# A change to a kernel

A Trainium2 kernel in raw Bass. Each change is traced through the code before it is run; then its result is given, and at the end why.

## The inputs

The reference program's inputs, by name, type and shape:

~~~text
L0_attn_X: float32 [32, 256, 128]
L0_attn_Wq: float32 [128, 64]
L0_attn_Wk: float32 [128, 64]
L0_attn_Wv: float32 [128, 128]
L0_ffn_classifier_weight: float32 [40, 128]
L0_ffn_e_score_correction_bias: float32 [40]
L0_ffn_gate_up_proj: float32 [40, 128, 128]
L0_ffn_down_proj: float32 [32, 128, 64]
L1_attn_xk: float32 [4, 128, 128]
L1_attn_xv: float32 [4, 128, 128]
L1_attn_time_decay: float32 [128, 1]
L1_attn_time_first: float32 [128, 1]
L1_attn_time_mix_k: float32 [1, 1, 128]
L1_attn_time_mix_v: float32 [1, 1, 128]
L1_attn_time_mix_r: float32 [1, 1, 128]
L1_attn_Wk: float32 [128, 128]
L1_attn_Wv: float32 [128, 128]
L1_attn_Wr: float32 [128, 128]
L1_attn_Wo: float32 [128, 128]
L1_ffn_q_w: float32 [128, 128]
L1_ffn_k_w: float32 [128, 128]
L1_ffn_v_w: float32 [128, 128]
L1_ffn_out_w: float32 [128, 128]
L1_ffn_gate_w: float32 [128, 128]
L1_ffn_gate_b: float32 [128]
L1_ffn_scale_w: float32 [16, 8]
L1_ffn_n1_g: float32 [128]
L1_ffn_n1_b: float32 [128]
L1_ffn_n2_g: float32 [128]
L1_ffn_n2_b: float32 [128]
L1_ffn_moe_gate_w: float32 [128, 8]
L1_ffn_moe_gate_b: float32 [8]
L1_ffn_w1: float32 [8, 128, 256]
L1_ffn_b1: float32 [8, 256]
L1_ffn_ln_g: float32 [8, 256]
L1_ffn_ln_b: float32 [8, 256]
L1_ffn_w2: float32 [8, 256, 128]
L1_ffn_b2: float32 [8, 128]
L1_ffn_res_scale: float32 [8]
~~~

## The kernel

This version passes the check below. Parts that the changes do not touch are left out, as marked.

~~~python
from contextlib import ExitStack, contextmanager
import concourse.bass as bass
from concourse import mybir
F32 = mybir.dt.float32
F32R = mybir.dt.float32r
BF16 = mybir.dt.bfloat16
I32 = mybir.dt.int32
U32 = mybir.dt.uint32
ALU = mybir.AluOpType
ACT = mybir.ActivationFunctionType
AX = mybir.AxisListType
P = 128
# ... lines 13 to 18 left out
def after(eng, sem, count):
    if isinstance(count, int) and count <= 0:
        return
    eng.wait_ge(sem, count)
# ... lines 23 to 28 left out
class Chain:
    def __init__(self, eng, sem, per, turn=None):
        self.eng, self.sem, self.per, self.turn = eng, sem, per, turn
# ... lines 32 to 39 left out
    def step_apart(self, ins):
        self.step(ins)
        self.eng.sem_inc(self.turn, 1)
# ... lines 43 to 84 left out
class Core:
    def __init__(self, nc, ctx, tiles):
# ... lines 87 to 89 left out
        self.X = sb("X", [P, tiles, D])
        self.stats = sb("stats", [P, tiles, 6])
        self.mean = sb("mean", [P, tiles, 1])
        self.rstd = sb("rstd", [P, tiles, 1])
        self.ident = sb("ident", [P, P])
        self.identb = sb("identb", [P, P], BF16)
def norm_phase(nc, K, name):
    with ExitStack() as c:
# ... lines 98 to 102 left out
        def _(v):
            ch = Chain(v, s["norm_chain"], MOMENT_STEPS + RSQRT_STEPS)
            ch.begin(0)
            st = [K.stats[:, :, i:i + 1] for i in range(6)]
# ... lines 107 to 109 left out
class FfnWeights:
    def __init__(self, nc, K, c, cls_w, down):
        ET, H = cls_w.shape
        ER, _, I = down.shape
        pairs = ER // 2
        sb = lambda nm, s, dt=F32: c.enter_context(nc.sbuf_tensor(nm, s, dt))
        K.ER, K.ET, K.I, K.pairs = ER, ET, I, pairs
        K.wg = [sb(f"wg{k}", [P, ER, I], F32R) for k in "hl"]
        K.wu = [sb(f"wu{k}", [P, ER, I], F32R) for k in "hl"]
        K.wd = sb("wd", [P, pairs, D])
        K.wc = sb("wc", [P, ET])
        K.bias = sb("cls_bias", [P, ET])
def prologue(nc, K, T, W):
    x_dram = T["L0_attn_X"]
    cls_w, cls_b, gate_up, down = (T[f"L0_ffn_{k}"] for k in ("classifier_weight", "e_score_correction_bias", "gate_up_proj", "down_proj"))
    ER, ET, I, pairs, H = K.ER, K.ET, K.I, K.pairs, D
    E, F = W.E, W.F
    T0 = K.tiles * P
    with ExitStack() as c:
# ... lines 129 to 134 left out
        ps = [c.enter_context(nc.psum_tensor(f"ps_w{i}", [P, 4, P], F32)) for i in range(2)]
# ... lines 136 to 147 left out
        def _(sp):
# ... lines 149 to 154 left out
            for i in range(loads):
                sp.dma_start(K.X[:, i * per:(i + 1) * per, :], xs[:, i * per:(i + 1) * per, :]).then_inc(s[f"x_loaded{i}"], 16)
# ... lines 157 to 165 left out
        def _(pool):
            pool.memset(ones[:], 1.0).then_inc(s["ones_set"], 1)
            pool.wait_ge(s["ones_set"], 1)
            pool.affine_select(out=K.ident[:], in_=ones[:], compare_op=ALU.is_equal, fill=0.0, base=0,
                               pattern=[[-1, P]], channel_multiplier=1).then_inc(s["ident_set"], 1)
            pool.wait_ge(s["ident_set"], 1)
            pool.tensor_copy(K.identb[:], K.ident[:])
# ... lines 173 to 193 left out
        def _(pe):
            pe.wait_ge(s["ident_set"], 1)
            for j in range(jobs):
# ... lines 197 to 206 left out
                for i in range(4):
                    if j < ER // 4:
                        m = pe.transpose(ps[j % 2][:, i, :], raw_gu[:, 4 * j + i, :], K.ident[:])
                    elif j < jobs - 1:
                        p = 4 * (j - ER // 4) + i
                        m = pe.transpose(ps[j % 2][:, i, :], raw_d[:, 2 * p:2 * p + 2, :].rearrange("p e f -> p (e f)"), K.ident[:])
                    elif i == 0:
                        m = pe.transpose(ps[j % 2][:, 0, 0:ET], raw_c[:], K.ident[0:ET, 0:ET])
# ... lines 215 to 222 left out
        def _(act):
            act.dma_start(raw_d[:], down.rearrange("e d f -> d e f")).then_inc(s["d_loaded"], 16)
            act.dma_start(K.bias[:], cls_b.rearrange("(a e) -> a e", a=1).to_broadcast([P, ET])).then_inc(s["b_loaded"], 16)
            for j in range(jobs - 1):
                act.wait_ge(s["turned"], j + 1)
                for to, frm in places(0, j):
                    m = act.copy(to, frm)
                m.then_inc(s["high_ready"], 1)
        @block.vector
        def _(v):
# ... lines 233 to 254 left out
            for i in range(loads):
                v.wait_ge(s[f"x_loaded{i}"], 16)
                for t in range(i * per, (i + 1) * per):
                    v.bn_stats(K.stats[:, t, :], K.X[:, t, :])
def l0_ffn(nc, K, name):
    ER, ET, pairs = K.ER, K.ET, K.pairs
    G = 4
    N = G * P
# ... lines 263 to 268 left out
    with ExitStack() as c:
        sb = lambda nm, s, dt=F32: c.enter_context(nc.sbuf_tensor(f"{nm}_{name}", s, dt))
        ps = lambda nm, s, dt=F32: c.enter_context(nc.psum_tensor(f"{nm}_{name}", s, dt))
# ... lines 272 to 275 left out
        wT = sb("wT", [ER, N])
# ... lines 277 to 284 left out
        gated = [sb(f"gated{i}", [P, N]) for i in range(2)]
# ... lines 286 to 290 left out
        s = c.enter_context(semaphores(nc, name, (
# ... lines 292 to 294 left out
            "outT_ready", "out_turned", "y_ready", "out_read", "route_chain", "out_chain", "turn",
# ... lines 296 to 298 left out
        def _(sp):
            for t in range(-1, n):
# ... lines 301 to 307 left out
                if t + 1 < n:
                    sp.wait_ge(s["wT_ready"], t + 2)
                    sp.dma_start(wrow[(t + 1) % 2], wT[:]).then_inc(s["w_stored"], 16)
# ... lines 311 to 321 left out
        def _(pe):
# ... lines 323 to 326 left out
            def body(t, par, prev, cur, nxt):
                for p in range(pairs):
# ... lines 329 to 345 left out
                    if nxt and p == 1:
                        pe.wait_ge(s["xn_ready"], t + 2)
                        after(pe, s["out_read"], t - 1)
                        for j in range(G):
                            m = pe.transpose(pm[:, j * P:(j + 1) * P], xn[1 - par][:, j, :], K.ident[:])
# ... lines 351 to 357 left out
                    if prev and p == 5:
                        pe.wait_ge(s["outT_ready"], t)
                        after(pe, s["logits_read"], t + 2 if nxt else 0)
                        for j in range(G):
                            m = pe.transpose(pm[:, j * P:(j + 1) * P], outT[:, j * P:(j + 1) * P], K.ident[:])
                        m.then_inc(s["out_turned"], 1)
                    if nxt and p == TURN_W:
                        pe.wait_ge(s["w_ready"], t + 2)
                        after(pe, s["out_read"], t if prev else 0)
                        for j in range(G):
                            m = pe.transpose(pm[0:ER, j * P:(j + 1) * P], w[:, j, 0:ER], K.ident[:])
# ... lines 369 to 375 left out
        def _(act):
            def body(t, par, prev, cur, nxt):
                for p in range(pairs):
                    if prev and p == LAG:
                        act.wait_ge(s["down_done"], t * pairs)
                        after(act, s["out_turned"], t - 1)
                        act.copy(outT[:], po[:]).then_inc(s["outT_ready"], 1)
# ... lines 383 to 387 left out
                    if nxt and p == 2:
                        act.wait_ge(s["xn_turned"], t + 2)
                        act.copy(xTh[1 - par][:], pm[:])
                        act.copy(xT[1 - par][:], pm[:]).then_inc(s["xT_ready"], 1)
# ... lines 392 to 394 left out
                    if nxt and p == TURN_W + 1:
                        act.wait_ge(s["w_turned"], t + 2)
                        after(act, s["w_stored"], 16 * (t + 1))
                        act.copy(wT[:], pm[0:ER, :]).then_inc(s["wT_ready"], 1)
            slots(act, n, body)
        @block.vector
        def _(v):
            route = Chain(v, s["route_chain"], 7, s["turn"])
            out = Chain(v, s["out_chain"], 2, s["turn"])
            v.memset(biased[:], BIG).then_inc(s["pad_set"], 1)
            v.wait_ge(s["pad_set"], 1)
            def gate(t, p):
# ... lines 407 to 409 left out
                v.tensor_tensor(gated[p % 2][:], silu[p % 2][:], pu[p % 2][:], ALU.mult).then_inc(s["gated_done"], 1)
            def weigh(t, p):
# ... lines 412 to 415 left out
                v.tensor_tensor(hid[p % HB][:], gated[p % 2][:], wide[p % WIDE][:], ALU.mult).then_inc(s["hid_done"], 1)
# ... lines 417 to 428 left out
            def write(t):
                out.step_apart(v.scalar_tensor_tensor(K.X[:, bass.ds(t * G, G), :], ysum[:], 0.5 * SCALE,
                                                      K.X[:, bass.ds(t * G, G), :], ALU.mult, ALU.add))
            def new_stats(t):
                for j in range(G):
                    m = v.bn_stats(K.stats[:, t * G + j, :], K.X[:, t * G + j, :])
                out.step(m)
                out.end()
            def norm(t, par):
                for j in range(G):
                    m = v.tensor_scalar(xn[par][:, j, :], K.X[:, t * G + j, :], K.mean[:, t * G + j, :],
                                        K.rstd[:, t * G + j, :], ALU.subtract, ALU.mult)
                m.then_inc(s["xn_ready"], 1)
            def center(t):
# ... lines 443 to 445 left out
                route.step(v.tensor_reduce(rmax[:], pl, AX.X, ALU.max))
                v.tensor_tensor(logit[:], pl, rmax[:, :, None].to_broadcast([P, G, ET]),
                                ALU.subtract).then_inc(s["logits_read"], 1)
            def softmax(t):
                v.wait_ge(s["exp_done"], t + 1)
                route.step(v.tensor_reduce(rsum[:], expd[:], AX.X, ALU.add))
# ... lines 452 to 464 left out
            def zero_weight(t, par):
                v.wait_ge(s["w_ready"], t + 1)
                v.sem_inc(s["turn"], 1)
                v.tensor_reduce(zero_w[par][:], w[:, :, ER:ET], AX.X, ALU.add).then_inc(s["zero_ready"], 1)
# ... lines 469 to 498 left out
def l0_attention(nc, K, wq_d, wk_d, wv_d, seq, name):
    DQ = wq_d.shape[1]
    R = seq // P
# ... lines 502 to 504 left out
    with ExitStack() as c:
        sb = lambda nm, s, dt=F32: c.enter_context(nc.sbuf_tensor(f"{nm}_{name}", s, dt))
        ps = lambda nm, s, dt=F32: c.enter_context(nc.psum_tensor(f"{nm}_{name}", s, dt))
# ... lines 508 to 515 left out
        pS, pT, pO = ps("pS", [P, W]), ps("pT", [P, W]), ps("pO", [P, R, D])
        s = c.enter_context(semaphores(nc, name, (
            "w_loaded", "mask_zero", "mask_set", "wq_scaled", "xn_ready", "xn_turned", "xT_ready", "qk_done", "v_done", "qk_ready",
            "v_ready", "scores_done", "masked", "max_ready", "exp_done", "probs_turned", "probsT_ready",
            "out_done", "inv_ready", "x_written", "turn")))
# ... lines 521 to 535 left out
        def _(pe):
            def body(t, par, prev, cur, nxt, pre):
# ... lines 538 to 543 left out
                if prev:
                    pe.wait_ge(s["exp_done"], t)
                    after(pe, s["probsT_ready"], t - 1)
                    for j in range(W // P):
                        m = pe.transpose(pT[:, j * P:(j + 1) * P], probs[:, j * P:(j + 1) * P], K.ident[:])
                    m.then_inc(s["probs_turned"], 1)
                if pre:
                    pe.wait_ge(s["xn_ready"], t + 3)
                    after(pe, s["xT_ready"], t + 2)
                    for j in range(R):
                        m = pe.transpose(px[:, j * P:(j + 1) * P], xn[:, j, :], K.ident[:])
                    m.then_inc(s["xn_turned"], 1)
                if prev:
                    pe.wait_ge(s["probsT_ready"], t)
                    pe.wait_ge(s["v_ready"], t)
                    after(pe, s["x_written"], t - 1)
                    pe.matmul(pO[:, 0, :], probsT[:, 0:P], val[1 - par][:, 0, :], start=True, stop=True)
                    pe.matmul(pO[:, 1, :], probsT[:, P:2 * P], val[1 - par][:, 0, :], start=True, stop=False)
                    pe.matmul(pO[:, 1, :], probsT[:, 2 * P:W], val[1 - par][:, 1, :], start=False,
                              stop=True).then_inc(s["out_done"], 1)
# ... lines 564 to 577 left out
        def _(act):
            def body(t, par, prev, cur, nxt, pre):
                if prev:
                    act.wait_ge(s["probs_turned"], t)
                    after(act, s["out_done"], t - 1)
                    act.copy(probsT[:], pT[:]).then_inc(s["probsT_ready"], 1)
                if pre:
                    act.wait_ge(s["xn_turned"], t + 3)
                    after(act, s["v_done"], t + 1)
                    act.copy(xT[par][:], px[:]).then_inc(s["xT_ready"], 1)
                if cur:
                    act.wait_ge(s["max_ready"], t + 1)
                    after(act, s["probs_turned"], t)
                    after(act, s["inv_ready"], t - 1)
                    act.activation(probs[:, 0:P], sc[:, 0:P], ACT.Exp, bias=nmax[:, 0:1], accum_out=sums[par][:, 0:1])
                    act.activation(probs[:, P:W], sc[:, P:W], ACT.Exp, bias=nmax[:, 1:2],
                                   accum_out=sums[par][:, 1:2]).then_inc(s["exp_done"], 1)
                if nxt:
                    act.wait_ge(s["qk_done"], t + 2)
                    after(act, s["scores_done"], t + 1)
                    act.copy(qk[:], pqk[:]).then_inc(s["qk_ready"], 1)
            slots(act, n, body, ahead=2)
        @block.vector
        def _(v):
            v.wait_ge(s["w_loaded"], 48)
            v.tensor_scalar(wq[:], wq[:], float(DQ) ** -0.5, None, ALU.mult).then_inc(s["wq_scaled"], 1)
            v.wait_ge(s["mask_set"], 1)
            def body(t, par, prev, cur, nxt, pre):
                if pre:
                    after(v, s["xn_turned"], t + 2)
                    for j in range(R):
                        i = (t + 2) * R + j
                        m = v.tensor_scalar(xn[:, j, :], K.X[:, i, :], K.mean[:, i, :], K.rstd[:, i, :],
                                            ALU.subtract, ALU.mult)
                    m.then_inc(s["xn_ready"], 1)
                if cur:
                    v.wait_ge(s["scores_done"], t + 1)
                    after(v, s["exp_done"], t)
                    v.tensor_tensor(sc[:], pS[:], mask[:], ALU.add).then_inc(s["masked"], 1)
                    v.wait_ge(s["masked"], t + 1)
                    v.tensor_reduce(nmax[:, 0:1], sc[:, 0:P], AX.X, ALU.max, negate=True)
                    v.tensor_reduce(nmax[:, 1:2], sc[:, P:W], AX.X, ALU.max, negate=True).then_inc(s["max_ready"], 1)
                if prev:
                    v.wait_ge(s["exp_done"], t)
                    after(v, s["x_written"], t - 1)
                    v.reciprocal(rinv[:], sums[1 - par][:]).then_inc(s["inv_ready"], 1)
                    v.wait_ge(s["inv_ready"], t)
                    v.wait_ge(s["out_done"], t)
                    for j in range(R):
                        i = (t - 1) * R + j
                        m = v.scalar_tensor_tensor(K.X[:, i, :], pO[:, j, :], rinv[:, j:j + 1], K.X[:, i, :], ALU.mult, ALU.add)
                    m.then_inc(s["x_written"], 1)
                    v.wait_ge(s["x_written"], t)
                    v.sem_inc(s["turn"], 1)
                    for j in range(R):
                        v.bn_stats(K.stats[:, (t - 1) * R + j, :], K.X[:, (t - 1) * R + j, :])
                if nxt:
                    v.wait_ge(s["v_done"], t + 2)
                    after(v, s["out_done"], t)
                    v.tensor_copy(val[1 - par][:], pv[:]).then_inc(s["v_ready"], 1)
            slots(v, n, body, ahead=2)
def rwkv(nc, K, T, seq, name):
    R = seq // P
    n = K.tiles // R
    CLAMP, KEPS = 60.0, 1e-8
    with ExitStack() as c:
        sb = lambda nm, s, dt=F32: c.enter_context(nc.sbuf_tensor(f"{nm}_{name}", s, dt))
        ps = lambda nm, s, dt=F32: c.enter_context(nc.psum_tensor(f"{nm}_{name}", s, dt))
        raw = sb("raw", [P, 4, P])
        wT = sb("wT", [P, 4, P])
        mix, omix = sb("mix", [P, 3]), sb("omix", [P, 3])
        tdec, first, decay = sb("tdec", [P, 1]), sb("first", [P, 1]), sb("decay", [P, 1])
        decays = sb("decays", [P, seq])
        xn = sb("xn", [P, R, D])
        xs = [sb(f"xs{i}", [P, seq + 1]) for i in range(2)]
        wnow, wbefore = sb("wnow", [P, 3, P]), sb("wbefore", [P, 3, P])
        kmin, kv = sb("kmin", [P, seq]), sb("kv", [P, seq])
        kc, th, o = ([sb(f"{k}{i}", [P, seq]) for i in range(2)] for k in ("kc", "th", "o"))
        sk, skv = sb("sk", [P, seq + 1]), sb("skv", [P, seq + 1])
        den, num = sb("den", [P, seq]), sb("num", [P, seq])
        gated = [sb(f"gated{i}", [P, seq]) for i in range(2)]
        inv1, inv2, near = sb("inv1", [P, P]), sb("inv2", [P, P]), sb("near", [P, P])
        denk = [sb(f"denk{i}", [P, seq]) for i in range(2)]
        keps, nmean = sb("keps", [P, 1]), sb("nmean", [P, K.tiles, 1])
        pkv = [ps(f"pkv{i}", [P, 2, seq]) for i in range(2)]
        px, pr, pO, pw = ps("px", [P, seq]), ps("pr", [P, seq]), ps("pO", [P, R, D]), ps("pw", [P, 4, P])
# ... lines 664 to 670 stand in the diff
            for i, w in enumerate(("Wk", "Wv", "Wr", "Wo")):
                sp.dma_start(raw[:, i, :], T[f"L1_attn_{w}"]).then_inc(s["loaded"], 16)
            for i, w in enumerate(("k", "v", "r")):
                sp.dma_start(mix[:, i:i + 1], T[f"L1_attn_time_mix_{w}"].rearrange("a b c -> c (a b)")).then_inc(s["loaded"], 16)
            sp.dma_start(tdec[:], T["L1_attn_time_decay"]).then_inc(s["loaded"], 16)
            sp.dma_start(first[:], T["L1_attn_time_first"]).then_inc(s["loaded"], 16)
        LOADS = 16 * 9
        @block.tensor
        def _(pe):
            pe.wait_ge(s["loaded"], LOADS)
            for i in range(4):
                m = pe.transpose(pw[:, i, :], raw[:, i, :], K.ident[:])
            m.then_inc(s["w_turned"], 1)
            def body(t, par, prev, cur, nxt, pre):
                if nxt:
                    if isinstance(t, int) and t == -1:
                        pe.wait_ge(s["w_mixed"], 1)
                    pe.wait_ge(s["xs_ready"], t + 2)
                    after(pe, s["kv_ready"], t)
                    after(pe, s["th_ready"], t + 1)
                    x = xs[1 - par]
                    for i, to in enumerate((pkv[1 - par][:, 0, :], pkv[1 - par][:, 1, :], pr[:])):
                        pe.matmul(to, wnow[:, i, :], x[:, 1:seq + 1], start=True, stop=False)
                        m = pe.matmul(to, wbefore[:, i, :], x[:, 0:seq], start=False, stop=True)
                    m.then_inc(s["proj_done"], 1)
                if pre:
                    pe.wait_ge(s["xn_ready"], t + 3)
                    after(pe, s["xs_ready"], t + 2)
                    for j in range(R):
                        m = pe.transpose(px[:, j * P:(j + 1) * P], xn[:, j, :], K.ident[:])
                    m.then_inc(s["xn_turned"], 1)
                if prev:
# ... lines 703 to 710 stand in the diff
        def _(act):
            act.wait_ge(s["loaded"], LOADS)
            act.activation(tdec[:], tdec[:], ACT.Exp).then_inc(s["set_chain"], 1)
            act.wait_ge(s["set_chain"], 1)
            act.activation(decay[:], tdec[:], ACT.Exp, scale=-1.0)
            act.activation(first[:], first[:], ACT.Exp).then_inc(s["setup"], 1)
            act.wait_ge(s["w_turned"], 1)
            act.copy(wT[:, 0:3, :], pw[:, 0:3, :])
            act.activation(wT[:, 3, :], pw[:, 3, :], ACT.Copy, scale=0.5).then_inc(s["w_ready"], 1)
            act.wait_ge(s["shift_set"], 2)
            def body(t, par, prev, cur, nxt, pre):
                if pre:
                    after(act, s["xn_turned"], t + 2)
                    for j in range(R):
                        i = (t + 2) * R + j
                        m = act.activation(xn[:, j, :], K.X[:, i, :], ACT.Identity, bias=nmean[:, i, :], scale=K.rstd[:, i, :])
                    m.then_inc(s["xn_ready"], 1)
                if cur:
                    act.wait_ge(s["den_ready"], t + 1)
                    after(act, s["o_ready"], t - 1)
                    after(act, s["o2_ready"], t - 1)
                    act.activation(denk[par][:], den[:], ACT.Identity, bias=keps[:]).then_inc(s["denk_ready"], 1)
                if nxt:
                    act.wait_ge(s["proj_done"], t + 2)
                    after(act, s["gated"], t)
                    act.activation(th[1 - par][:], pr[:], ACT.Tanh, scale=0.5).then_inc(s["th_ready"], 1)
                    act.wait_ge(s["kmin_ready"], t + 2)
                    act.activation(kc[1 - par][:], kmin[:], ACT.Exp).then_inc(s["kc_ready"], 1)
                if pre:
# ... lines 740 to 745 stand in the diff
            v.memset(keps[:], KEPS).then_inc(s["shift_set"], 1)
            v.scalar_tensor_tensor(nmean[:], K.mean[:], -1.0, K.rstd[:], ALU.mult, ALU.mult).then_inc(s["shift_set"], 1)
            for i in range(2):
                v.memset(xs[i][:, 0:1], 0.0)
            v.memset(sk[:, 0:1], 0.0)
            v.memset(skv[:, 0:1], 0.0)
            v.wait_ge(s["loaded"], LOADS)
            v.tensor_scalar(omix[:], mix[:], -1.0, 1.0, ALU.mult, ALU.add)
            v.wait_ge(s["setup"], 1)
            v.tensor_copy(decays[:], decay[:].to_broadcast([P, seq])).then_inc(s["set_chain"], 1)
            v.wait_ge(s["set_chain"], 2)
            v.wait_ge(s["w_ready"], 1)
            for i in range(3):
                v.tensor_scalar(wnow[:, i, :], wT[:, i, :], mix[:, i:i + 1], None, ALU.mult)
                m = v.tensor_scalar(wbefore[:, i, :], wT[:, i, :], omix[:, i:i + 1], None, ALU.mult)
            m.then_inc(s["w_mixed"], 1)
            ch = Chain(v, s["chain"], 3)
            def body(t, par, prev, cur, nxt, pre):
                if cur:
                    ch.begin(t)
                    after(v, s["o_ready"], t)
                    v.wait_ge(s["kc_ready"], t + 1)
                    v.tensor_tensor_scan(sk[:, 1:seq + 1], decays[:], kc[par][:], 0.0, ALU.mult, ALU.add)
                    v.tensor_tensor(kv[:], kc[par][:], pkv[par][:, 1, :], ALU.mult).then_inc(s["kv_ready"], 1)
                    v.wait_ge(s["kv_ready"], t + 1)
                    after(v, s["denk_ready"], t)
                    v.scalar_tensor_tensor(den[:], kc[par][:], first[:], sk[:, 0:seq], ALU.mult, ALU.add).then_inc(s["den_ready"], 1)
                    ch.step(v.tensor_tensor_scan(skv[:, 1:seq + 1], decays[:], kv[:], 0.0, ALU.mult, ALU.add))
                if nxt:
                    v.wait_ge(s["proj_done"], t + 2)
                    after(v, s["kc_ready"], t + 1)
                    v.tensor_scalar(kmin[:], pkv[1 - par][:, 0, :], CLAMP, None, ALU.min).then_inc(s["kmin_ready"], 1)
                if cur:
                    ch.step(v.scalar_tensor_tensor(num[:], kv[:], first[:], skv[:, 0:seq], ALU.mult, ALU.add))
                    v.wait_ge(s["th_ready"], t + 1)
                    after(v, s["o2_ready"], t - 1)
                    v.scalar_tensor_tensor(gated[par][:], th[par][:], 1.0, num[:], ALU.add, ALU.mult).then_inc(s["gated"], 1)
                    v.wait_ge(s["denk_ready"], t + 1)
                    ch.step(v.reciprocal(inv1[:], denk[par][:, 0:P]))
                    v.wait_ge(s["gated"], t + 1)
                    after(v, s["out_done"], t - 1)
                    v.tensor_tensor(o[par][:, 0:P], gated[par][:, 0:P], inv1[:], ALU.mult).then_inc(s["o_ready"], 1)
# ... lines 788 to 799 stand in the diff
            ch = Chain(pool, s["inv_chain"], 10)
            half = slice(P, 2 * P)
            def body(t, par):
                pool.wait_ge(s["denk_ready"], t + 1)
                after(pool, s["o2_ready"], t)
                d = denk[par][:, half]
                ch.begin(t)
                ch.step(pool.tensor_scalar(inv2[:].bitcast(I32), d.bitcast(I32), -1.0, RECIPROCAL_SEED, ALU.mult, ALU.add))
                for _ in range(3):
                    ch.step(pool.tensor_tensor(near[:], d, inv2[:], ALU.mult))
                    ch.step(pool.tensor_scalar(near[:], near[:], -1.0, 2.0, ALU.mult, ALU.add))
                    ch.step(pool.tensor_tensor(inv2[:], near[:], inv2[:], ALU.mult))
                pool.wait_ge(s["gated"], t + 1)
                after(pool, s["out_done"], t - 1)
                pool.tensor_tensor(o[par][:, half], gated[par][:, half], inv2[:], ALU.mult).then_inc(s["o2_ready"], 1)
                ch.end()
            for t in range(n):
                body(t, t % 2)
HEADS_A_GROUP = 4
ROWS = P // HEADS_A_GROUP
def l1_ffn(nc, K, T, W, seq, name, out=None):
    with ExitStack() as c:
        Y = c.enter_context(nc.sbuf_tensor(f"Y_{name}", [P, K.tiles, TOKEN_ROW], F32))
        l1_attention(nc, K, Y, T, seq, name + "a")
        norm_phase(nc, K, name + "n")
        l1_experts(nc, K, Y, T, W, name + "e", out)
def l1_attention(nc, K, Y, T, seq, name):
    H, HD = T["L1_ffn_scale_w"].shape
    R = seq // P
    assert R == 2 and H * HD == D and 3 * HD < ROWS
    n = K.tiles // R
    HG = HEADS_A_GROUP
    NG = H // HG
    HH = H // 2
    USED = 3 * HD
    LAST = P - 1
    WEIGH_SLOTS = (6, 11, 14)
    PB = 8
    SM = float(HD) ** -0.5
    QC, KC, ZC, VC = 0, D, 2 * D, 2 * D + H
    WIDTH = 3 * D + H
    BAND_DMAS, ROW_DMAS = 16 * HG, 16
    with ExitStack() as c:
        sb = lambda nm, s, dt=F32: c.enter_context(nc.sbuf_tensor(f"{nm}_{name}", s, dt))
        ps = lambda nm, s, dt=F32: c.enter_context(nc.psum_tensor(f"{nm}_{name}", s, dt))
        wall = sb("wall", [P, WIDTH])
        wo, wgate, gb = sb("wo", [P, D]), sb("wgate", [P, D]), sb("gb", [P, 1])
        sw, swq = sb("sw", [P, H, HD]), sb("swq", [P, H, HD])
        xn, xT, th, qs = sb("xn", [P, R, D]), sb("xT", [P, seq]), sb("th", [P, R, H]), sb("qs", [P, R, H, HD])
        qrow, krow = sb("qrow", [P, R, H, ROWS]), sb("krow", [P, R, H, ROWS])
        qT = [sb(f"qT{i}", [P, NG // 2, seq], F32R) for i in range(2)]
        qD = [sb(f"qD{i}", [P, NG, HG, seq], F32R) for i in range(2)]
        kT = [sb(f"kT{i}", [P, NG, seq], F32R) for i in range(2)]
        vnew = sb("vnew", [P, R, D])
        va = [sb(f"va{i}", [P, R, H, ROWS]) for i in range(2)]
        nmax = sb("nmax", [P, R, H])
        mrow = [sb(f"mrow{i}", [HH, seq], F32R) for i in range(2)]
        probs = [sb(f"probs{i}", [P, 2, seq]) for i in range(PB)]
        av = [sb(f"av{i}", [P, NG // 2, seq]) for i in range(2)]
        rden, on, onT = sb("rden", [P, R, HH]), sb("on", [P, R, D]), sb("onT", [P, seq])
        tg, og = sb("tg", [P, seq]), sb("og", [P, seq])
        p1 = [ps(f"p1{i}", [P, R, seq]) for i in range(2)]
        p2 = [ps(f"p2{i}", [P, 2, seq]) for i in range(2)]
        pav = ps("pav", [P, NG // 2, seq])
        pA = ps("pA", [P, R, 2 * seq])
        pC = ps("pC", [P, 2 * seq])
        s = c.enter_context(semaphores(nc, name, (
            "loaded", "set_chain", "w_set", "rows_zeroed", "y_formed", "va_ready", "pturn", "xn_ready", "xn_turned", "xT_ready", "proj_done", "v_ready",
            "qs_ready", "qhi_ready", "qlo_ready", "klo_ready", "kq_turned", "kT_ready", "qT_ready", "qD_loaded0", "qD_loaded1",
            "smax_done", "nmax_done", "nmax_turned", "mrow_ready", "max_loaded0", "max_loaded1",
            "scores_done", "exp_done", "av_done", "av_ready", "av_turned", "rden_ready", "on_ready", "on_turned",
            "onT_ready", "gate_done", "tg_ready", "og_ready", "attn_done", "y_written", "turn")))
        block = c.enter_context(nc.Block())
        LOADS = 16 * 7
        @block.sync
        def _(sp):
            sp.dma_start(wall[:, QC:QC + D], T["L1_ffn_q_w"]).then_inc(s["loaded"], 16)
            sp.dma_start(wall[:, KC:KC + D], T["L1_ffn_k_w"]).then_inc(s["loaded"], 16)
            sp.dma_start(wall[:, VC:VC + D], T["L1_ffn_v_w"]).then_inc(s["loaded"], 16)
            sp.dma_start(wo[:], T["L1_ffn_out_w"]).then_inc(s["loaded"], 16)
# ... lines 880 to 896 left out
        def _(pool):
# ... lines 898 to 904 left out
            def max_rows(t, par, half):
                pool.wait_ge(s["mrow_ready"], 2 * t + half + 1)
                pool.sem_inc(s["pturn"], 1)
# ... lines 908 to 910 left out
            def body(t, par, prev, cur, nxt, pre):
                if nxt:
                    pool.wait_ge(s["v_ready"], t + 2)
                    after(pool, s["av_done"], H * t)
                    pool.sem_inc(s["pturn"], 1)
                    pool.tensor_copy(va[1 - par][:, :, :, 0:HD],
                                     vnew[:].rearrange("p r (h d) -> p r h d", h=H)).then_inc(s["va_ready"], 1)
                if pre:
                    pool.wait_ge(s["xn_ready"], t + 3)
                    pool.sem_inc(s["pturn"], 1)
                    pool.tensor_copy(Y[:, bass.ds((t + 2) * R, R), 0:D], xn[:]).then_inc(s["y_formed"], 1)
# ... lines 922 to 927 left out
        def _(pe):
# ... lines 929 to 947 left out
            def turn_rows(half):
                for r in range(R):
                    for g in range(2):
                        f = slice((2 * half + g) * HG, (2 * half + g + 1) * HG)
                        o = slice(g * seq + r * P, g * seq + (r + 1) * P)
                        pe.transpose(pA[:, 0, o], krow[:, r, f, :], K.ident[:])
                        m = pe.transpose(pA[:, 1, o], qrow[:, r, f, :], K.ident[:])
                m.then_inc(s["kq_turned"], 1)
            def turn_max(t, half):
                pe.wait_ge(s["nmax_done"], H * t + HH * (half + 1))
                for r in range(R):
                    m = pe.transpose(pC[0:HH, r * P:(r + 1) * P], nmax[:, r, HH * half:HH * (half + 1)], K.ident[:])
# ... lines 960 to 974 left out
            def turn_av(t, half):
                pe.wait_ge(s["av_ready"], 2 * t + half + 1)
                for r in range(R):
                    for g in range(2):
                        o = (r * 2 + g) * P
                        m = pe.transpose(pC[:, o:o + P], av[half][:, g, r * P:(r + 1) * P], K.ident[:])
                m.then_inc(s["av_turned"], 1)
            def body(t, par, prev, cur, nxt, pre):
                for b in range(H):
# ... lines 984 to 998 left out
                    if b == 2 and pre:
# ... lines 1000 to 1002 left out
                        for r in range(R):
                            m = pe.transpose(pA[:, 0, r * P:(r + 1) * P], xn[:, r, :], K.ident[:])
# ... lines 1005 to 1018 left out
                    if b == 6 and prev:
                        pe.wait_ge(s["on_ready"], 2 * t)
                        for r in range(R):
                            m = pe.transpose(pC[:, r * P:(r + 1) * P], on[:, r, :], K.ident[:])
# ... lines 1023 to 1060 left out
        def _(act):
# ... lines 1062 to 1067 left out
            def body(t, par, prev, cur, nxt, pre):
                for b in range(H):
# ... lines 1070 to 1074 left out
                    if b == 0 and nxt:
                        act.wait_ge(s["kq_turned"], 2 * (t + 1) + 2)
                        act.copy(kT[1 - par][:, NG // 2:NG, :], pA[:, 0, :]).then_inc(s["kT_ready"], 1)
                    if b == 2 and cur:
                        act.wait_ge(s["nmax_turned"], 2 * t + 2)
                        after(act, s["max_loaded1"], ROW_DMAS * t)
                        act.copy(mrow[1][:], pC[0:HH, 0:seq]).then_inc(s["mrow_ready"], 1)
                    if b == 2 and pre:
                        act.wait_ge(s["xn_turned"], t + 3)
                        after(act, s["proj_done"], t + 2)
                        act.copy(xT[:], pA[:, 0, 0:seq]).then_inc(s["xT_ready"], 1)
                    if b == 3 and prev:
                        act.wait_ge(s["av_done"], H * t)
                        after(act, s["av_turned"], 2 * (t - 1))
                        act.copy(av[1][:], pav[:]).then_inc(s["av_ready"], 1)
                    if b == 4 and pre:
# ... lines 1091 to 1094 left out
                        for r in range(R):
                            act.copy(krow[:, r, :, 0:2 * HD].rearrange("p h (k d) -> p h k d", k=2).bitcast(F32R),
                                     pA[:, r, KC:KC + D].rearrange("p (h a d) -> p h a d", h=H, a=1).to_broadcast([P, H, 2, HD]))
                        after(act, s["va_ready"], t + 2)
                        act.copy(vnew[:], pA[:, :, VC:VC + D]).then_inc(s["v_ready"], 1)
                    if b == 6 and prev:
                        act.wait_ge(s["on_turned"], t)
                        after(act, s["og_ready"], t - 1)
                        act.copy(onT[:], pC[:, 0:seq]).then_inc(s["onT_ready"], 1)
                    if b == 6 and pre:
                        act.wait_ge(s["qs_ready"], t + 3)
                        act.copy(twice(qrow, 2), qs[:].rearrange("p r (h a) d -> p (r h) a d", a=1).to_broadcast([P, R * H, 2, HD])).then_inc(s["qhi_ready"], 1)
# ... lines 1107 to 1109 left out
                    if b == 9 and pre:
                        act.wait_ge(s["kq_turned"], 2 * (t + 2) + 1)
                        act.copy(kT[par][:, 0:NG // 2, :], pA[:, 0, :]).then_inc(s["kT_ready"], 1)
                    if b == 11 and nxt:
                        act.wait_ge(s["nmax_turned"], 2 * (t + 1) + 1)
                        after(act, s["max_loaded0"], ROW_DMAS * (t + 1))
                        act.copy(mrow[0][:], pC[0:HH, 0:seq]).then_inc(s["mrow_ready"], 1)
                    if b == 12 and cur:
                        act.wait_ge(s["av_done"], H * t + HH)
                        after(act, s["av_turned"], 2 * t - 1 if prev else 0)
                        act.copy(av[0][:], pav[:]).then_inc(s["av_ready"], 1)
            slots(act, n, body, ahead=2)
        @block.vector
        def _(v):
# ... lines 1124 to 1131 left out
            v.tensor_reduce(wall[:, ZC:ZC + H], swq[:], AX.X, ALU.add).then_inc(s["w_set"], 1)
# ... lines 1133 to 1136 left out
            def maxima(t, h):
# ... lines 1138 to 1140 left out
                v.tensor_reduce(nmax[:, :, h], p1[h % 2][:], AX.X, ALU.max, negate=True).then_inc(s["nmax_done"], 1)
# ... lines 1142 to 1156 left out
            def body(t, par, prev, cur, nxt, pre):
                for b in range(H):
                    if nxt:
                        maxima(t + 1, b)
                    if b == 0 and pre:
                        after(v, s["xn_turned"], t + 2)
                        after(v, s["y_formed"], t + 2)
                        for r in range(R):
                            m = v.tensor_scalar(xn[:, r, :], K.X[:, (t + 2) * R + r, :], K.mean[:, (t + 2) * R + r, :],
# ... lines 1166 to 1188 left out
                    if b == 12 and prev:
                        v.wait_ge(s["attn_done"], t)
                        v.wait_ge(s["y_formed"], t)
                        v.tensor_tensor(Y[:, bass.ds((t - 1) * R, R), 0:D], pA[:, 1, 0:seq].rearrange("p (r d) -> p r d", r=R),
                                        Y[:, bass.ds((t - 1) * R, R), 0:D], ALU.add).then_inc(s["y_written"], 1)
                    if b == 14 and prev:
                        v.wait_ge(s["y_written"], t)
                        v.sem_inc(s["turn"], 1)
                        for r in range(R):
                            v.bn_stats(K.stats[:, (t - 1) * R + r, :], Y[:, (t - 1) * R + r, 0:D])
# ... lines 1199 to 1215 left out
        self.earlier, self.ones = sb("earlier", [P, P], BF16), sb("ones", [P, P], BF16)
# ... lines 1217 to 1223 left out
def l1_experts(nc, K, Y, T, W, name, out=None):
# ... lines 1225 to 1236 left out
    with ExitStack() as c:
        sb = lambda nm, s, dt=F32: c.enter_context(nc.sbuf_tensor(f"{nm}_{name}", s, dt))
        ps = lambda nm, s, dt=F32: c.enter_context(nc.psum_tensor(f"{nm}_{name}", s, dt))
# ... lines 1240 to 1253 left out
        owner, before, row = (sb(k, [P, W.blocks]) for k in ("owner", "before", "row"))
        owner_i, row_i = sb("owner_i", [P, W.blocks], I32), sb("row_i", [P, W.blocks], I32)
        own_hot = sb("own_hot", [E, W.blocks])
        par = sb("par", [P, 5, W.blocks])
# ... lines 1258 to 1271 left out
        py = ps("py", [P, Q, D])
        phx = [p[:].rearrange("p q f -> p (q f)") for p in ph]
        s = c.enter_context(semaphores(nc, name, (
# ... lines 1275 to 1279 left out
            "yg_loaded0", "yg_loaded1", "yg_loaded2", "weight_chain", "z_chain", "padded", "py_read", "yn_ready", "yp_ready", "x_written", "x_shifted", "stored", "all_issued")))
# ... lines 1281 to 1285 left out
        def _(pool):
# ... lines 1287 to 1291 left out
            for u in range(n1):
                pool.wait_ge(s["pos_ready"], u + 1)
                for i in range(STARTS[u], STARTS[u] + SIZES[u]):
                    pool.indirect_dma_start(W.sorted, bass.IndirectOffsetOnAxis(pos[:, i:i + 1].bitcast(U32), 0),
                                            Y[:, i, :], None).then_inc(s["scattered"], 16)
            pool.sem_inc(s["all_issued"], 1)
            for k in range(n2):
                pool.wait_ge(s["y_ready"], k + 1)
                for q in range(Q):
                    pool.indirect_dma_start(W.result, bass.IndirectOffsetOnAxis(xb[k % XB][:, q, D:D + 1].bitcast(U32), 0),
                                            yb[k % YB][:, q, :], None).then_inc(s[f"y_out{k % YB}"], 16)
        @block.sync
        def _(sp):
# ... lines 1305 to 1308 left out
            for e in range(E):
                at = sp.value_load(pad_idx[0:1, e:e + 1], min_val=0, max_val=E * W.region + E * P - P)
                sp.dma_start(W.sorted[bass.ds(at, P), :], W.pad_row[:, e, :]).then_inc(s["padded"], 16)
# ... lines 1312 to 1317 left out
            for k in range(n2):
                if k >= XB:
                    sp.wait_ge(s[f"y_out{(k - XB) % YB}"], 16 * Q * ((k - XB) // YB + 1))
                for q in range(Q):
                    at = first_row(k, q) if k else begun[q]
                    sp.dma_start(xb[k % XB][:, q, :], W.sorted[bass.ds(at, P), :]).then_inc(s[f"xb_loaded{k % XB}"], 16)
# ... lines 1324 to 1329 left out
            if out is not None:
                rows = out.rearrange("b (t p) d -> p (b t) d", p=P)
                for u in range(n3):
                    tok = slice(u * G3, (u + 1) * G3)
                    sp.wait_ge(s["x_written"], u + 1)
                    sp.dma_start(rows[:, tok, :], K.X[:, tok, :]).then_inc(s["stored"], 16)
                sp.wait_ge(s["stored"], 16 * n3)
        @block.tensor
        def _(pe):
            def turn(u):
                pe.wait_ge(s["x1_ready"], u + 1)
                after(pe, s["x1T_ready"], u - 1)
                for j in range(SIZES[u]):
                    m = pe.transpose(phx[u % 2][:, j * P:(j + 1) * P], Y[:, STARTS[u] + j, 0:D], K.ident[:])
# ... lines 1344 to 1362 left out
            turn(0)
            for u in range(n1):
                logits(u)
                if u + 1 < n1:
                    turn(u + 1)
# ... lines 1368 to 1381 left out
            def turn_in(k):
                pe.wait_ge(s[f"xb_loaded{k % XB}"], 16 * Q * (k // XB + 1))
                after(pe, s["xT_ready"], k)
                for q in range(Q):
                    m = pe.transpose(px[:, q * P:(q + 1) * P], xb[k % XB][:, q, 0:D], K.ident[:])
                m.then_inc(s["x_turned"], 1)
            def first(k):
# ... lines 1389 to 1391 left out
                for q in range(Q):
                    e = experts[k][q]
                    pe.matmul(ph[k % 2][:, q, :], W.ones3[:], W.b3[:, bass.ds(e, 1), 0:F].rearrange("k a f -> k (a f)"),
                              start=True, stop=False)
                    m = pe.matmul(ph[k % 2][:, q, :], xT[k % 2][:, q * P:(q + 1) * P],
                                  w1[:, bass.ds(e, 1), :].rearrange("p a f -> p (a f)"), start=False, stop=True)
                    if q % 2:
                        m.then_inc(s["h_done"], 1)
            def turn_hidden(k):
                pe.wait_ge(s["hn_ready"], k + 1)
                after(pe, s["gl_ready"], k)
                for q in range(Q):
                    for f in range(FC):
                        m = pe.transpose(pT[:, f, q * P:(q + 1) * P], hn[k % 2][:, q, f * P:(f + 1) * P], K.ident[:])
                m.then_inc(s["h_turned"], 1)
            def second(k):
                pe.wait_ge(s["gl_ready"], k + 1)
                after(pe, s["py_read"], k)
                for q in range(Q):
                    e = experts[k][q]
                    pe.matmul(py[:, q, :], W.ones3[:], W.b3[:, bass.ds(e, 1), F:F + D].rearrange("k a f -> k (a f)"),
                              start=True, stop=False)
                    for f in range(FC):
                        m = pe.matmul(py[:, q, :], gl[k % 2][:, f, q * P:(q + 1) * P],
                                      w2[:, f, bass.ds(e, 1), :].rearrange("p a f -> p (a f)"), start=False, stop=(f == FC - 1))
# ... lines 1417 to 1430 left out
        def _(act):
# ... lines 1432 to 1437 left out
            def turned(u):
                act.wait_ge(s["x1_turned"], u + 1)
                after(act, s["logits_done"], u - 1)
                act.copy(x1T[u % 2][:, 0:SIZES[u] * P], phx[u % 2][:, 0:SIZES[u] * P]).then_inc(s["x1T_ready"], 1)
# ... lines 1442 to 1454 left out
            act.copy(par[:], pT[:, 0, 0:5 * W.blocks].rearrange("p (i b) -> p i b", i=5)).then_inc(s["par_ready"], 1)
            act.wait_ge(s["par_ready"], 1)
            act.activation(first_gelu[:], par[:, 4, 0:1], ACT.Gelu)
            for k in range(-1, n2 + 1):
                if k + 1 < n2:
                    act.wait_ge(s["x_turned"], k + 2)
                    after(act, s["h_done"], k * Q // 2)
                    act.copy(xT[(k + 1) % 2][:], px[:]).then_inc(s["xT_ready"], 1)
# ... lines 1463 to 1478 left out
            for u in range(n3):
                act.wait_ge(s[f"yg_loaded{u % YG}"], 16 * (u // YG + 1))
                after(act, s["x_written"], u - 1)
# ... lines 1482 to 1486 left out
        def _(v):
# ... lines 1488 to 1501 left out
            def route(u):
# ... lines 1503 to 1517 left out
                rch.step(v.tensor_reduce(chosen[:, tok], index[:, 0:g, :], AX.X, ALU.max))
# ... lines 1519 to 1521 left out
                rch.step(v.tensor_reduce(hsum[:], hot[u % 2][:, 0:g, :].rearrange("p g e -> p e g"), AX.X, ALU.add))
# ... lines 1523 to 1536 left out
            def place(u):
# ... lines 1538 to 1542 left out
                pch.step(v.tensor_reduce(rank[:, 0:g], ranked[:, 0:g, :], AX.X, ALU.add))
# ... lines 1544 to 1559 left out
            ch.step(v.tensor_reduce(need[:], over[:], AX.X, ALU.add))
# ... lines 1561 to 1563 left out
            ch.step(v.tensor_reduce(owner[:], past[:], AX.X, ALU.add))
            ch.step(v.tensor_tensor(past_n[:], past[:], need[:, None, :].to_broadcast([P, W.blocks, E]), ALU.mult))
            ch.step(v.tensor_reduce(before[:], past_n[:], AX.X, ALU.add))
# ... lines 1567 to 1573 left out
            for u in range(n3):
                tok = slice(u * G3, (u + 1) * G3)
                v.tensor_tensor(K.X[:, tok, :], K.X[:, tok, :], W.n2b[:, None, :].to_broadcast([P, G3, D]),
# ... lines 1577 to 1580 left out
            for k in range(n2 + 3):
                hch.begin(k)
                j = k - 3
                if j >= 0:
# ... lines 1585 to 1597 left out
                    for q in range(Q):
                        m = v.bn_stats(st[:, Q + q, :], yb[j % YB][:, q, 0:D])
                if k < n2:
                    for q in range(Q):
                        if q % 2 == 0:
                            v.wait_ge(s["h_done"], (k * Q + q) // 2 + 1)
                        m = v.bn_stats(st[:, q, :], ph[k % 2][:, q, :])
# ... lines 1605 to 1610 left out
                if j >= 0:
# ... lines 1612 to 1615 left out
                    v.sem_inc(s["y_ready"], 1)
# ... lines 1617 to 1621 left out
            def add(u):
                tok = slice(u * G3, (u + 1) * G3)
                v.wait_ge(s["yp_ready"], u + 1)
                v.tensor_tensor(K.X[:, tok, :], K.X[:, tok, :], yn[u % 2][:], ALU.add).then_inc(s["x_written"], 1)
            def new_stats(u):
                v.wait_ge(s["x_written"], u + 1)
                for j in range(G3):
                    v.bn_stats(K.stats[:, u * G3 + j, :], K.X[:, u * G3 + j, :])
# ... lines 1630 to 1638 left out
    B, S, _ = x.shape
    with ExitStack() as ctx:
        K = Core(nc, ctx, B * S // P)
# ... lines 1642 to 1682 left out
~~~

## The check

Each version is built for the chip and then run in the instruction-level simulator with its race detector on. The run must end, and the outputs must be finite and agree with the reference within bounds. A version can fail by a data race, a semaphore race, a deadlock, NaN or inf, wrong values, a read of memory that it has not written, or a refusal by the build. The simulator fills memory that was never written with NaN and refuses most reads of bytes that still belong to an earlier tile.

## Change 1, to the kernel above

~~~diff
--- before.py
+++ after.py
@@ -664,7 +664,7 @@
         s = c.enter_context(semaphores(nc, name, (
             "loaded", "w_turned", "w_ready", "setup", "set_chain", "xn_ready", "xn_turned", "xs_ready",
             "w_mixed", "proj_done", "kmin_ready", "kc_ready", "th_ready", "chain", "kv_ready", "o_ready", "out_done",
-            "x_written", "turn", "shift_set", "den_ready", "denk_ready", "gated", "inv_chain", "o2_ready")))
+            "x_written", "turn", "shift_set", "den_ready", "denk_ready", "gated", "inv_chain", "o2_ready", "stats_taken")))
         block = c.enter_context(nc.Block())
         @block.sync
         def _(sp):
@@ -703,8 +703,10 @@
                     pe.wait_ge(s["o_ready"], t)
                     pe.wait_ge(s["o2_ready"], t)
                     after(pe, s["x_written"], t - 1)
+                    after(pe, s["stats_taken"], t - 1)
                     for j in range(R):
-                        m = pe.matmul(pO[:, j, :], o[1 - par][:, j * P:(j + 1) * P], wT[:, 3, :], start=True, stop=True)
+                        pe.matmul(pO[:, j, :], K.ident[:], K.X[:, (t - 1) * R + j, :], start=True, stop=False)
+                        m = pe.matmul(pO[:, j, :], o[1 - par][:, j * P:(j + 1) * P], wT[:, 3, :], start=False, stop=True)
                     m.then_inc(s["out_done"], 1)
             slots(pe, n, body, ahead=2)
         @block.scalar
@@ -740,6 +742,9 @@
                     act.wait_ge(s["xn_turned"], t + 3)
                     after(act, s["proj_done"], t + 1)
                     act.copy(xs[par][:, 1:seq + 1], px[:]).then_inc(s["xs_ready"], 1)
+                if prev:
+                    act.wait_ge(s["out_done"], t)
+                    act.copy(K.X[:, bass.ds((t - 1) * R, R), :], pO[:]).then_inc(s["x_written"], 1)
             slots(act, n, body, ahead=2)
         @block.vector
         def _(v):
@@ -788,12 +793,9 @@
                     ch.end()
                 if prev:
                     v.wait_ge(s["out_done"], t)
-                    v.tensor_tensor(K.X[:, bass.ds((t - 1) * R, R), :], pO[:], K.X[:, bass.ds((t - 1) * R, R), :],
-                                    ALU.add).then_inc(s["x_written"], 1)
-                    v.wait_ge(s["x_written"], t)
-                    v.sem_inc(s["turn"], 1)
                     for j in range(R):
-                        v.bn_stats(K.stats[:, (t - 1) * R + j, :], K.X[:, (t - 1) * R + j, :])
+                        m = v.bn_stats(K.stats[:, (t - 1) * R + j, :], pO[:, j, :])
+                    m.then_inc(s["stats_taken"], 1)
             slots(v, n, body, ahead=2)
         @block.gpsimd
         def _(pool):
~~~

### Trace

1. The hunks in order.
 - Semaphore list of `rwkv`: adds `"stats_taken"`.
 - PE, `prev`: adds `after(pe, s["stats_taken"], t - 1)`, and puts a matmul of `K.ident` with `K.X[:, (t - 1) * R + j, :]` in front of the output matmul, which now has `start=False`. It touches `pO`, `K.X` and `out_done`.
 - ACT, end of body: waits `out_done` at t, copies `pO[:]` into `K.X[:, bass.ds((t - 1) * R, R), :]`, and increments `x_written`.
 - DVE, `prev`: the add into `K.X`, the `x_written` wait and the `turn` increment go. `bn_stats` now reads `pO[:, j, :]`, and its last instruction increments `stats_taken`.

2. New names and legality.
 - `stats_taken` is in the list, and `K.X` and `K.ident` are written by earlier phases.
 - The new matmul is `K.ident[:]` (128x128 fp32, stationary) against `K.X[...]` (128x128 fp32, moving), both in SBUF, out to fp32 PSUM. The shapes fit: K = 128, M = 128, N = 128.
 - `bn_stats` from PSUM is also written as `v.bn_stats(st[:, q, :], ph[k % 2][:, q, :])`; DVE may read PSUM and has one PSUM input here. The ACT copy reads fp32 PSUM and writes fp32 SBUF. Nothing here is illegal.

3. Accumulation in `pO`. `pO` is `[P, R, D]` with R = 2 and D = 128 (`H * HD == D` and the transposes give 128): 2 x 128 x 4 = 1024 bytes, so both j lie in one 2 KiB bank.
 - The order is j=0 start, j=0 finish, j=1 start, j=1 finish. Does the second `start=True` ruin the first sum? It clears bits, not data, and group 0 is already complete. The value is X + o.T @ wT, the same sum as the removed add, with the 0.5 still inside `wT[:, 3, :]`. The values hold.

4. Reuse of `pO`.
 - At t=1, `after(..., 0)` returns at once for both guards.
 - At t=2, PE needs `x_written` >= 1 (the ACT copy of t=1) and `stats_taken` >= 1 (the second `bn_stats` of t=1).
 - At the last trip t=n it needs n-1 of each. The first `bn_stats` has no increment, but it precedes the second on a strict FIFO. PE therefore cannot overwrite `pO` before both readers finish.

5. `K.X`. Could the ACT write meet the PE read of the same rows? ACT has `act.wait_ge(s["out_done"], t)`, and `out_done` sits on the last matmul; matmuls complete in program order, so the reads are over.
 - The earlier reader of rows group t-1 is the `xn` activation, on ACT itself three trips before. Its `xn_ready` count feeds `xn_turned`, then `xs_ready`, then the projection and everything up to `o_ready`. Those reads are long finished.
 - DVE no longer reads `K.X` in this body, so dropping the `x_written` wait there leaves no read of `K.X` open. The removed `turn` increment went only with the add-then-stats pair.

6. Semaphore ownership. `x_written` is now incremented by ACT alone, once a trip, and read by PE alone. `stats_taken` is incremented by DVE alone. No mixed increments meet one wait.

7. Deadlock. Run trip t=1.
 - PE's `prev` needs `o_ready` 1 and `o2_ready` 1, both from trip 0 of DVE and Pool. Its `nxt` needs `xs_ready` 3 and `th_ready` 2, from ACT trip 0. Its `pre` needs `xn_ready` 4, which ACT gives at the head of trip 1.
 - ACT reaches the new wait only after `xn`, `denk`, `th`, `kc` and `xs` of trip 1. These need `den_ready` 2 and `kmin_ready` 3 from DVE, and `proj_done` 3 and `xn_turned` 4 from PE, the last two before PE's `prev` ends.
 - DVE's `cur` needs `denk_ready` 2, from ACT before its new wait. At t=2 PE waits for `x_written` 1, from ACT trip 1, which depends on `out_done` 1 and on the earlier waits of ACT's trip 1. No cycle closes.
 - At trip n, ACT has only `prev` left and PE issues it from `o_ready` n. It ends.

8. The two readers of `pO`. ACT does `act.wait_ge(s["out_done"], t)` then `act.copy(K.X[...], pO[:])`. DVE does `v.wait_ge(s["out_done"], t)` then two `bn_stats(..., pO[:, j, :])`. Does anything put one behind the other?
 - `x_written` is waited on by PE only, and the DVE wait for it was removed. `stats_taken` is waited on by PE only.
 - At t=1 both engines may be released by the same step of `out_done` from 0 to 1. ACT may be there already, since it waits at the end of its body; DVE waits there after its `o_ready` multiply. Nothing else in trip t makes ACT's copy wait for the `bn_stats` or the reverse.
 - Both read the same 1 KiB of one bank, on all 128 partitions, hence all four quadrants. The PSUM page of the Trainium skill says two different engines on one bank and quadrant at once raise `PSUM_COLLISION`, a ScalarE read with a VectorE read included, and that the readers mostly get wrong data. It asks for a semaphore guard per bank and quadrant.

9. Was this pair guarded before? The old `prev` had one PSUM reader, the DVE add; the stats came from SBUF `K.X`. In the printed parts of this body, `pr` and `px` are read by ACT, and `pkv` by DVE. So the change creates the first ACT/DVE overlap on a bank here. Read against read is no data hazard in the ordinary sense, so failure rests on the check counting a bank conflict between two readers.

10. Weighing. Accumulation, reuse, `K.X` order, counts and liveness all close. One fault stands open: ACT copy and DVE `bn_stats` on the `pO` bank, released by the same `out_done` and ordered by nothing on every trip 1..n. The forecast is a PSUM bank conflict reported as a race, with a pass left possible if concurrent reads are not counted.

Verdict before the run: it fails with a data race (chance of passing: 32 in 100).

### Result

The version failed with a data race.

~~~text
PsumBankConflict: PSUM bank conflict (core 0): DVE READ(pO_r1) and the earlier Activation READ(pO_r1) both use PSUM bank 4, partitions 0-31, and nothing orders them: the earlier instruction is Activation instruction #2222 and engine DVE is only synchronized with Activation instructions through #2218.
Prior Instruction I-20424 : ACT TensorCopy wait:S[out_done_r1]>=1 out=[dt.float32@X_set:[[8192, 128], [1, 256]]] in=[dt.float32@pO_r1_set:[[256, 128], [1, 256]]]  update:S[x_written_r1]++1
Current Instruction I-20668 : DVE BNStats wait:S[out_done_r1]>=1 out=[dt.float32@stats_set:[[384, 128], [1, 6]]] in=[dt.float32@pO_r1_set:[[256, 128], [1, 128]]] 
~~~

## Trying a fix

Step 8 found this fault. The message's Activation #2222 is the copy of `pO`, and the DVE `BNStats` meets it on bank 4 with both at `out_done_r1` >= 1. A DVE wait for `x_written` orders the readers and completes the final copy before DVE ends.

~~~diff
--- before.py
+++ after.py
@@ -794,4 +794,5 @@
                 if prev:
                     v.wait_ge(s["out_done"], t)
+                    v.wait_ge(s["x_written"], t)
                     for j in range(R):
                         m = v.bn_stats(K.stats[:, (t - 1) * R + j, :], pO[:, j, :])
~~~

ACT's copy raises `x_written` to t on completion, so both `bn_stats` of trip t start after it. The new risk is a cycle: ACT's trip t needs only `den_ready` t+1, `kmin_ready` t+2 and `gated` t from DVE, all issued before this wait, and PE's `prev` needs only trip t-1's counts. No cycle closes. What remains is a fault in later trips that the early stop hid. Chance of passing: 88 in 100.

The patched version passed the check.

The pass confirms that putting DVE's reads behind ACT's copy clears the conflict; the patched version was not run on a chip. The patch cures the fault and gives up the overlap of the two reads. An ACT wait for `stats_taken` at t before the copy would also order them. The try's "ACT's trip t needs only" is false: `after(act, s["o_ready"], t - 1)` waits for another DVE count, raised in an earlier trip, so it closes no cycle.

## Why change 1 failed

The rule that decides the case is that two engines may not use one PSUM bank and quadrant at once, reads included; the check applies it, and the Trainium skill's PSUM page gives it. The collision would be expected on a chip whenever the two reads overlap in time (not run). Before the change nothing had to order two readers of `pO`: in the printed lines DVE alone read it, for the add.

The trace in hindsight. The forecast was right, and step 8 decided it. The result settles the doubt left in step 9, "failure rests on the check counting a bank conflict between two readers": it counts one. The patched version keeps the identity matmul, the ACT copy into `K.X` and the `bn_stats` from `pO`, so its pass agrees with steps 3, 4 and 5 in the simulator. Steps 4, 7 and 8 take the trip numbers from `slots`, whose definition is not printed; the message's wait at `out_done` 1 agrees with a first `prev` trip at t=1.

To carry over. When a change gives a PSUM bank a second reading engine in the same quadrant, check that waits order the two readers with each other, not just each after the matmul and before its next overwrite; ScalarE and VectorE reads of one bank and quadrant collide when they overlap in time, whichever bytes they read.
